# Decoder layer: self-attention, quantised cross product and block-sparse feed-forward

A Trainium2 kernel in raw Bass, and a series of changes to it. Each change is traced through the code, then its result is given.

The kernel runs eight token tiles, in two batches of four, through self-attention, a quantised product with the context, and a feed-forward part whose hidden units are picked as the first maximum of each block of 64. Most float32 operands are cut into a rounded part, written by ScalarE, and a remainder, written by VectorE or Pool, and TensorE multiplies the parts. The list `JOBS` numbers the TensorE jobs of the first phases; job n uses PSUM bank n % 6, and the counts in `mm_done` and `bank_free` follow that numbering. SBUF tensors are placed by hand in KB and share bytes over time, and each engine has its own stream, ordered against the others only by named semaphores. The feed-forward part runs over `NG` groups, the first `PLAIN` of them traced one by one and the rest mostly in hardware loops.

## The inputs

The reference program's inputs, by name, type and shape:

~~~text
x: float32 [2, 512, 1024]
ctx_4096: float32 [2, 1024, 1024]
L0_attn_Wqkv: float32 [1024, 768]
L0_attn_bqkv: float32 [768]
L0_attn_Wo: float32 [256, 1024]
L0_attn_bo: float32 [1024]
L0_xattn_x1_scale: float32 [1]
L0_xattn_x1_zp: float32 [1]
L0_xattn_x2_scale: float32 [1]
L0_xattn_x2_zp: float32 [1]
L0_ffn_c1_w: float32 [16, 1024]
L0_ffn_c2_w: float32 [3584, 16]
L0_ffn_w1: float32 [3584, 1024]
L0_ffn_w2t: float32 [3584, 1024]
~~~

## The kernel

This version passes the check below. Parts that the changes do not touch are left out, as marked.

~~~python
from contextlib import ExitStack
import concourse.bass as bass
from concourse import mybir
P = 128
F32 = mybir.dt.float32
F32R = mybir.dt.float32r
BF16 = mybir.dt.bfloat16
ALU = mybir.AluOpType
ACT = mybir.ActivationFunctionType
AX = mybir.AxisListType
KB = 1024
BANK = 512
U1_BANK = 4
RING = 6
EPS = 1e-5
WARM = 44
FLOOR = -2.0 ** 120
ROUND = 12582912.0
QMAX = 255.0
CENTRE = 128.0
def job_order():
    both = lambda kind, a: [(kind, a, 0), (kind, a, 1)]
    jobs = both("T1", 0) + both("T1", 1) + both("T1", 2) + [("V", 0, 0)] + both("T1", 3) + [("V", 0, 1)]
    jobs += [("Q", 0, 0), ("Q", 0, 1)] + both("T1", 4) + [("Q", 0, 2)] + both("T1", 5)
    jobs += [("Q", 0, 3)] + both("T1", 6) + both("T1", 7)
    jobs += [("S", 0, i) for i in range(4)]
    jobs += [("Q", 1, c) for c in range(4)] + both("V", 1)
    jobs += [("PT", 0, i) for i in range(4)] + [("S", 1, i) for i in range(4)] + both("O", 0)
    jobs += [("PT", 1, i) for i in range(4)]
    jobs += both("WO", 0) + both("WO", 1) + both("O", 1)
    for t in range(2, 6):
        jobs += both("WO", t)
    jobs += both("CB", 0) + both("WO", 6) + both("XA", 0) + both("WO", 7) + both("XA", 1) + both("CB", 1)
    for t in range(2, 7):
        jobs += both("XA", t)
    jobs += both("T3", 0) + both("T3", 1) + both("XA", 7)
    for t in range(2, 6):
        jobs += both("T3", t)
    jobs += [("U", 0)] + both("T3", 6) + both("T3", 7)
    return jobs
JOBS = job_order()
NJ = len(JOBS)
PLAIN = 2
FIRST_ORDER = [(0, 0), (1, 0), (0, 1), (1, 1)]
PLAIN_ORDER = [(0, 1), (1, 1), (0, 0), (1, 0)]
FAST_ORDER = [(0, 0), (0, 1), (1, 1), (1, 0)]
C_BANK = {(0, 0): 4, (0, 1): 2, (1, 1): 1, (1, 0): 0}
FIRST_C_BANK = {(0, 0): 5, (1, 0): 0, (0, 1): 2, (1, 1): 1}
FIRST_BANKS = [3, 4, 5, 0, 2, 1, 3, 4, 5, 0, 2, 1, 3, 4, 5, 0]
UNIT_BANKS = [5, 3, 4, 1, 2, 0, 5, 3, 4, 1, 2, 0, 5, 3, 4, 1]
SUMS = ("u2", "u4", "c11", "u7", "v22", "c12", "c22", "c21")
CHAINS = [(0, 0, 1), (0, 1, 1), (0, 2, 2), (0, 4, 4), (1, 0, 2), (1, 2, 2), (1, 4, 2), (1, 6, 2), (2, 0, 4), (2, 4, 2), (2, 6, 2)]
W_ORDER = (2, 0, 1)
HI_KINDS = ("T1", "Q", "V", "PT", "O", "T3")
def nth(*job):
    return JOBS.index(job)
def last_in(b):
    return max(n for n in range(NJ) if n % RING == b)
def nth_hi(*job):
    return sum(j[0] in HI_KINDS for j in JOBS[:nth(*job)])
def nth_chain(rnd, t):
    return next(n for n, (r, first, count) in enumerate(CHAINS) if r == rnd and first <= t < first + count)
def decoder_layer(nc, x_in, ctx_in, wqkv, bqk, bv, wo, bo, s1, z1, s2, z2, c1, c2, w1, w2, out):
    D = x_in.shape[2]
    NT = x_in.shape[0]
    NB = 2
    TB = NT // NB
    KD = D // P
    HD = wqkv.shape[3]
    DC = HD // P
    RANK = c1.shape[2]
    SLOTS = P // RANK
    BLK = 64
    NG = c2.shape[0]
    GH = c2.shape[2]
    GJ = GH // P
    SB = TB * P
    SCALE = 1.0 / 16.0
    assert (D, NT, HD, GH, SB, HD ** 0.5) == (1024, 8, 256, BANK // 2, BANK, 1 / SCALE)
    base = (nc.sbuf_base + 31) // 32 * 32
    def at(name, kb, shape, dt):
        t = nc.alloc_sbuf_tensor_at(name, shape, dt, offset=base + int(kb * KB))
        size = 2 if dt == BF16 else 4
        for d in shape[1:]:
            size *= d
        assert base + int(kb * KB) + size <= nc.sbuf_usable_end, name
        return t
# ... lines 88 to 106 left out
    Wo_hi = at("Wo_hi", 112, [P, DC, D], F32R)
    Wo_lo = at("Wo_lo", 120, [P, DC, D], F32R)
    q2_sum = [at(f"q2_sum{b}", kb, [P, D], F32R) for b, kb in enumerate((200, 88))]
    spread = at("spread", 152, [P, 2, D], BF16)
    ones_r = at("ones_r", 204, [P, P], F32R)
    corr = at("corr", 128, [P, NB, D], F32)
    q1 = at("q1", 136, [P, 4, D], BF16)
    q1T = at("q1T", 160, [P, 2, KD, P], BF16)
    xn3 = [at(f"xn3_{i}", kb, [P, D], F32) for i, kb in enumerate((112, 116, 144, 148))]
    c1_raw = at("c1_raw", 142, [P, KD, RANK], F32)
    c1_cut = at("c1_cut", 156, [P, KD, SLOTS, RANK], F32R)
    H = KD // 2
    T_hi = {n: at(f"T{n}_hi", 96 + 16 * i, [P, H, SB], F32R) for i, n in enumerate((1, 2, 4))}
    T_lo = {n: at(f"T{n}_lo", 104 + 16 * i, [P, H, SB], F32R) for i, n in enumerate((1, 2, 4))}
    h_hi = at("h_hi", 144, [P, GJ, NT * P], F32R)
    h_lo = at("h_lo", 152, [P, GJ, NT * P], F32R)
    w2_hi = at("w2_hi", 160, [P, GJ, D], F32R)
    w2_lo = at("w2_lo", 168, [P, GJ, D], F32R)
    lo_r11, lo_r12, lo_r21, lo_r22, cut_tmp, lo_A11, lo_S1, slot0, slot1, slot2 = (
        at(n, 176 + 2 * i, [P, H, P], F32R) for i, n in enumerate((
# ... lines 127 to 176 left out
    with ExitStack() as ctx:
        banks = ctx.enter_context(nc.psum_tensor("bank", [P, 8 * BANK], F32))
# ... lines 179 to 185 left out
        def sem(name):
            return ctx.enter_context(nc.semaphore(name))
# ... lines 188 to 244 left out
        A_lo_done = sem("A_lo_done")
        comb_done = sem("comb_done")
        w2_hi_done = sem("w2_hi_done")
        w2_lo_done = sem("w2_lo_done")
        T_summing = sem("T_summing")
        T_hi_done = sem("T_hi_done")
        T_lo_done = sem("T_lo_done")
        floor_ready = sem("floor_ready")
        c2_done = sem("c2_done")
        score_done = sem("score_done")
        pick_ready = sem("pick_ready")
        prod_done = sem("prod_done")
        p1_copied = sem("p1_copied")
        sum_done = sem("sum_done")
        hid_done = sem("hid_done")
        h_hi_done = sem("h_hi_done")
        h_lo_done = sem("h_lo_done")
        unit_done = sem("unit_done")
        unit_added = sem("unit_added")
        def job_bank(*job):
            return bank[nth(*job) % RING]
# ... lines 266 to 269 left out
        def on_act(rnd, t):
            return rnd == 2 or rnd == 1 and t < TB
        def nth_var(rnd, t):
            return t if rnd == 1 else TB + t
# ... lines 274 to 276 left out
        NU = 2 * NT
        PAIRS = NT // 2
# ... lines 279 to 282 left out
        def fast(g, per, n):
            return (g - PLAIN) * per + (n + 1)
        def summed(g, name):
            return fast(g, len(SUMS), SUMS.index(name))
# ... lines 287 to 296 left out
        def pair_order(g):
            swapped = isinstance(g, int) and 0 < g < PLAIN
            return (2, 3, 0, 1) if swapped else (0, 1, 2, 3)
        def unit_banks(g):
            return FIRST_BANKS if isinstance(g, int) and g == 0 else UNIT_BANKS
# ... lines 302 to 312 left out
        def _(sp):
# ... lines 314 to 357 left out
            def next_group(g, last):
# ... lines 359 to 361 left out
                if not last:
                    sp.wait_ge(c2_done, g + 2)
                    load_c2(g + 2)
                sp.wait_ge(unit_done, g * NU + NU)
# ... lines 366 to 381 left out
        def _(pool):
            nc.gpsimd.memset(id_f[:, :], 0.0).then_inc(ident_zeroed, 1)
            pool.wait_ge(ident_zeroed, 1)
            nc.gpsimd.affine_select(out=id_f[:, :], in_=id_f[:, :], compare_op=ALU.not_equal, fill=1.0,
                                    base=0, pattern=[[-1, P]], channel_multiplier=1).then_inc(ident_ready, 1)
            for n, i in enumerate(W_ORDER):
                for h in range(2):
# ... lines 389 to 393 left out
                    nc.gpsimd.tensor_tensor(W_lo[:, i, k, :], W_raw[:, i, k, :], W_hi[:, i, k, :].bitcast(F32),
                                            ALU.subtract).then_inc(W_lo_done, 1)
            pool.wait_ge(bias_loaded, 48)
            for t in range(NT):
                pool.wait_ge(normed, t + 1)
                nc.gpsimd.tensor_tensor(x[:, t, :], x[:, t, :], bo_b[:, :], ALU.add).then_inc(bo_added, 1)
            def add_q2(b, i):
                if i == 1:
                    if b == 0:
                        pool.wait_ge(bo_added, NT)
                    pool.wait_ge(q2_done, KD * (b + 1))
                else:
                    pool.wait_ge(summing, b * (KD - 2) + i - 1)
                add = q2_sum[b][:, :].bitcast(F32) if i > 1 else q2[b][:, 0, :]
                nc.gpsimd.tensor_tensor(q2_sum[b][:, :], add, q2[b][:, i, :],
                                        ALU.add).then_inc(q2_summed if i == KD - 1 else summing, 1)
            def cut_Wo():
                pool.wait_ge(Wo_hi_done, 1)
                nc.gpsimd.tensor_tensor(Wo_lo[:, :, :], Wo_raw[:, :, :], Wo_hi[:, :, :].bitcast(F32),
                                        ALU.subtract).then_inc(Wo_lo_done, 1)
            for i in range(NB * KD):
                pool.wait_ge(ctx_rounded, i + 1)
                if i == KD:
                    add_q2(0, 1)
                    add_q2(0, 2)
                    pool.wait_ge(mm_done, nth("Q", 1, 3) + 1)
                nc.gpsimd.tensor_scalar(q2[i // KD][:, i % KD, :], ctx_slot[i % 4], -(ROUND + CENTRE), 1.0,
                                        ALU.add, ALU.mult).then_inc(q2_done, 1)
                if i == KD + 3:
                    add_q2(0, 3)
            add_q2(0, 4)
            add_q2(0, 5)
            cut_Wo()
            add_q2(0, 6)
            add_q2(0, 7)
            pool.wait_ge(c1_hi_done, 1)
            odd = c1_cut[:, :, :, :].rearrange("p k (a s) r -> p k a s r", s=2)[:, :, :, 1, :]
            nc.gpsimd.tensor_tensor(odd, c1_wide.to_broadcast([P, KD, SLOTS // 2, RANK]), odd.bitcast(F32),
                                    ALU.subtract).then_inc(c1_done, 1)
            for i in range(1, KD):
                add_q2(1, i)
            def add_corr(t):
                pool.wait_ge(normed, NT + t + 1)
                pool.wait_ge(bank_free, nth("CB", t // TB, 1) + 1)
                nc.gpsimd.tensor_tensor(x[:, t, :], x[:, t, :], corr[:, t // TB, :], ALU.add).then_inc(corr_added, 1)
            def norm3(t):
                pool.wait_ge(rstd_ready, nth_chain(2, t) + 1)
                if t >= 4:
                    pool.wait_ge(mm_done, nth("T3", t - 4, 1) + 1)
                nc.gpsimd.tensor_scalar(xn3[t % 4][:, :], x[:, t, :], rstd[:, t:t + 1], nmr[:, t:t + 1], ALU.mult,
                                        ALU.add).then_inc(normed3, 1)
            def lo_A(g, i, raw, hi, lo):
                pool.wait_ge(A_hi_done, cuts_before(g) + (i + 1))
                nc.gpsimd.tensor_tensor(lo[:, :, :], raw[:, :, :], hi[:, :, :].bitcast(F32), ALU.subtract).then_inc(A_lo_done, 1)
            def lo_w2(g, j):
                pool.wait_ge(w2_hi_done, g * GJ + (j + 1))
                nc.gpsimd.tensor_tensor(w2_lo[:, j, :], w2_raw[:, j, :], w2_hi[:, j, :].bitcast(F32), ALU.subtract).then_inc(w2_lo_done, 1)
            def plain_lo(g, i):
                lo_A(g, i, raws[i], (slot0, slot1, slot2, cut_tmp)[i], (lo_A11, lo_r12, lo_r21, lo_r22)[i])
            steps = [0]
            def T_step(dst, a, b, op, half):
                k = slice(2 * half, 2 * half + 2)
                a, b = (v[:, k, :].bitcast(F32) for v in (a, b))
                nc.gpsimd.tensor_tensor(dst[:, k, :], a, b, op).then_inc(T_summing, 1)
                steps[0] += 1
                pool.wait_ge(T_summing, steps[0])
            def sum_T1(half):
                T_step(T_raw[1], B12[0], B11[0], ALU.subtract, half)
                T_step(T_raw[1], T_raw[1], B12[1], ALU.add, half)
                T_step(T_raw[1], T_raw[1], B11[1], ALU.subtract, half)
            def sum_T2(half):
                T_step(T_raw[2], B22[0], T_raw[1], ALU.subtract, half)
                T_step(T_raw[2], T_raw[2], B22[1], ALU.add, half)
            def sum_T4(half):
                T_step(T_raw[4], B21[0], T_raw[2], ALU.subtract, half)
                T_step(T_raw[4], T_raw[4], B21[1], ALU.add, half)
            def sum_T3(half):
                T_step(T3_part, B22[0], B12[0], ALU.subtract, half)
                T_step(T3_part, T3_part, B22[1], ALU.add, half)
                T_step(T_raw[3], T3_part, B12[1], ALU.subtract, half)
            def lo_T(n, half):
                pool.wait_ge(T_hi_done, 2 * (1, 2, 4, 3).index(n) + half + 1)
                k = slice(2 * half, 2 * half + 2)
                nc.gpsimd.tensor_tensor(T_lo[n][:, k, :], T_raw[n][:, k, :], T_hi[n][:, k, :].bitcast(F32),
                                        ALU.subtract).then_inc(T_lo_done, 1)
            plain_lo(0, 0)
            for t in range(NT):
                add_corr(t)
            nc.gpsimd.iota(order[:, :], pattern=[[-1, BLK]], base=BLK, channel_multiplier=0,
                           allow_small_or_imprecise_dtypes=True).then_inc(order_ready, 1)
            for t in range(6):
                norm3(t)
            for i in range(1, 4):
                plain_lo(0, i)
            for t in range(6, NT):
                norm3(t)
            lo_w2(0, 0)
            lo_w2(0, 1)
            pool.wait_ge(bank_free, NJ)
            pool.wait_ge(mm_done, nth("XA", NT - 1, 1) + 1)
            sum_T1(0)
            sum_T1(1)
            pool.wait_ge(u1_done, 1)
            sum_T2(0)
            sum_T2(1)
# ... lines 499 to 515 left out
            def combine(g, n, dst, a, b, op):
                nc.gpsimd.tensor_tensor(dst[:, :, :], a[:, :, :], b[:, :, :], op).then_inc(comb_done, 1)
                pool.wait_ge(comb_done, fast(g, 4, n))
            with pool.Fori(PLAIN, NG) as g:
# ... lines 520 to 536 left out
        def _(act):
            def roots(rnd, t):
                n = nth_chain(rnd, t)
                s = slice(t, t + CHAINS[n][2])
                if on_act(rnd, t):
                    act.wait_ge(var_done, nth_var(rnd, s.stop - 1) + 1)
                else:
                    act.wait_ge(mv_done, s.stop if rnd == 0 else NT + s.stop - TB)
                nc.scalar.activation(sdev[:, s], var[rnd][:, s] if on_act(rnd, t) else mv[:, s, 1], ACT.Sqrt, bias=eps,
                                     scale=4.0).then_inc(sdev_ready, 1)
# ... lines 547 to 553 left out
            def norm(rnd, t):
                act.wait_ge(rstd_ready, nth_chain(rnd, t) + 1)
                if rnd == 0 and t >= 2:
                    act.wait_ge(mm_done, nth("T1", t - 2, 1) + 1)
                if rnd == 1 and t < 2:
                    act.wait_ge(q2_done, 2 * KD - 1 + t)
                if rnd == 1 and t >= 2:
                    act.wait_ge(q1_done, t - 1)
                dst = xn[:, t % 2, :]
                mul, add = (qmul, qadd) if rnd == 1 else (rstd, nmr)
                func = ACT.Relu if rnd == 1 else ACT.Identity
                nc.scalar.activation(dst, x[:, t, :], func, bias=add[:, t:t + 1],
                                     scale=mul[:, t:t + 1]).then_inc(normed, 1)
            def hi_T(rnd, t, h):
                job = ("T1" if rnd == 0 else "T3", t, h)
                act.wait_ge(mm_done, nth(*job) + 1)
                nc.scalar.activation(
                    xT_hi[t // TB][:, 4 * h:4 * h + 4, (t % TB) * P:(t % TB + 1) * P],
                    job_bank(*job)[:, :].rearrange("p (k m) -> p k m", k=4), ACT.Copy).then_inc(hi_done, 1)
            def hi_W(i, h):
                act.wait_ge(W_loaded[i][h], 16)
                k = slice(h * KD // 2, (h + 1) * KD // 2)
                nc.scalar.activation(W_hi[:, i, k, :], W_raw[:, i, k, :], ACT.Copy).then_inc(W_hi_done, 1)
            def hi_Q(b, c):
                act.wait_ge(mm_done, nth("Q", b, c) + 1)
# ... lines 579 to 585 left out
            def hi_V(b, i):
                act.wait_ge(vbias_added, 2 * b + i + 1)
                if (b, i) == (0, 0):
                    for s, pv in enumerate(value_halves(0, 0)):
                        last = nc.scalar.activation(v_hi[0][:, s, :], pv, ACT.Copy)
                    last.then_inc(hi_done, 1)
                    return
                nc.scalar.activation(v_hi[b][:, 2 * i:2 * i + 2, :],
                                     job_bank("V", b, i)[:, :].rearrange("p (t d) -> p t d", t=2),
                                     ACT.Copy).then_inc(hi_done, 1)
            def exp(b, i):
                n = b * TB + i
# ... lines 598 to 602 left out
                nc.scalar.activation(probs[:, i, :], job_bank("S", b, i)[:, :], ACT.Exp, bias=nbias[:, n:n + 1],
                                     scale=SCALE, accum_out=psum_row[:, n:n + 1]).then_inc(exp_done, 1)
            def hi_PT(b, i):
                act.wait_ge(mm_done, nth("PT", b, i) + 1)
                nc.scalar.activation(pT_hi[:, :, i * P:(i + 1) * P],
                                     job_bank("PT", b, i)[:, :].rearrange("p (k m) -> p k m", k=TB),
                                     ACT.Copy).then_inc(hi_done, 1)
            def hi_O(b, c):
                act.wait_ge(mm_done, nth("O", b, c) + 1)
                nc.scalar.activation(oT_hi[b][:, c, :], job_bank("O", b, c)[:, :], ACT.Copy).then_inc(hi_done, 1)
            def scale_ctx(i):
                act.wait_ge(ctx_loaded[i % 4], 16 * (i // 4 + 1))
                nc.scalar.activation(ctx_slot[i % 4], ctx_slot[i % 4], ACT.Relu, bias=qp[:, 3:4],
                                     scale=inv2).then_inc(ctx_scaled, 1)
            def copy_q1T(t):
                act.wait_ge(q1T_done, t + 1)
                if t >= 2:
                    act.wait_ge(mm_done, nth("XA", t - 2, 1) + 1)
                nc.scalar.activation(q1T[:, t % 2, :, :], q1T_bank.rearrange("p (k m) -> p k m", k=KD),
                                     ACT.Copy).then_inc(q1T_copied, 1)
            def centre_q1(t):
                act.wait_ge(q1_rounded, t + 1)
                if t == 0:
                    act.wait_ge(uncentre_ready, 1)
                if t == 3:
                    act.wait_ge(c1_done, 1)
                if t >= 4:
                    act.wait_ge(q1T_done, t - 3)
                nc.scalar.activation(q1[:, t % 4, :], xn[:, t % 2, :], ACT.Identity, bias=uncentre, scale=1.0,
                                     accum_out=q1_sum[:, t:t + 1]).then_inc(q1_done, 1)
            def hi_A(g, i, src, slot):
                nc.scalar.activation(slot[:, :, :], src[:, :, :], ACT.Copy).then_inc(A_hi_done, 1)
            def plain_hi(g, i):
                if i == 0:
                    if g == 0:
                        act.wait_ge(mm_done, nth("O", 1, 1) + 1)
                    else:
                        act.wait_ge(hid_done, 4 * g)
                act.wait_ge(r_loaded[i], 16 * g + 16)
                hi_A(g, i, raws[i], (slot0, slot1, slot2, cut_tmp)[i])
            def hi_w2(g, j):
                act.wait_ge(w2_loaded[j], g * 16 + 16)
                if isinstance(g, int) and g == 0:
                    act.wait_ge(mm_done, nth("XA", NT - 1, 1) + 1)
                nc.scalar.activation(w2_hi[:, j, :], w2_raw[:, j, :], ACT.Copy).then_inc(w2_hi_done, 1)
            def hi_T_sum(n, half):
                act.wait_ge(T_summing, {1: 3, 2: 8, 4: 12, 3: 17}[n] + {1: 3, 2: 2, 4: 2, 3: 3}[n] * half)
                k = slice(2 * half, 2 * half + 2)
                nc.scalar.activation(T_hi[n][:, k, :], T_raw[n][:, k, :], ACT.Copy).then_inc(T_hi_done, 1)
            def copy_p1(g):
                act.wait_ge(prod_done, fast(g, 4, 0))
                nc.scalar.activation(p1, bank[0][:, :], ACT.Copy).then_inc(p1_copied, 1)
            def hi_u(b):
                if b == 0:
                    act.wait_ge(mm_done, nth("U", 0) + 1)
                else:
                    act.wait_ge(u1_done, 1)
                nc.scalar.activation(u_stack[:, b * SB:(b + 1) * SB], u_bank[b][:, :], ACT.Copy).then_inc(u_hi_done, 1)
            def hi_h(g, r, b):
                if isinstance(g, int) and g < PLAIN:
                    act.wait_ge(hid_done, 4 * g + c_order(g).index((r, b)) + 1)
                else:
                    act.wait_ge(sum_done, summed(g, f"c{r + 1}{b + 1}"))
                nc.scalar.activation(h_hi[:, r, b * SB:(b + 1) * SB], bank[c_bank(g, r, b)][:, :],
                                     ACT.Relu).then_inc(h_hi_done, 1)
            def both(f, *a):
                f(*a, 0)
                f(*a, 1)
# ... lines 671 to 705 left out
            for i in range(4):
                scale_ctx(i)
            for c in range(4):
                hi_Q(1, c)
                scale_ctx(2 * c + 4)
                scale_ctx(2 * c + 5)
            hi_V(1, 0)
            scale_ctx(12)
            scale_ctx(13)
            scale_ctx(14)
            hi_V(1, 1)
            act.wait_ge(mm_done, nth("V", 1, 1) + 1)
            act.dma_start(Wo_raw[:, :, :], wo).then_inc(Wo_loaded, 16)
            scale_ctx(15)
            for i in range(TB):
                hi_PT(0, i)
            act.wait_ge(Wo_loaded, 16)
            nc.scalar.activation(Wo_hi[:, :, :], Wo_raw[:, :, :], ACT.Copy).then_inc(Wo_hi_done, 1)
            for i in range(TB):
                exp(1, i)
            hi_O(0, 0)
            hi_O(0, 1)
            for i in range(TB):
                hi_PT(1, i)
            act.wait_ge(root_table, 1)
            nc.scalar.activation(eps_root, eps, ACT.Sqrt)
            act.wait_ge(c1_loaded, 16)
            nc.scalar.activation(c1_cut[:, :, :, :], c1_wide.to_broadcast([P, KD, SLOTS, RANK]),
                                 ACT.Copy).then_inc(c1_hi_done, 1)
            variance(1, 0)
            variance(1, 1)
# ... lines 737 to 753 left out
            roots(1, 4)
            variance(2, 0)
            copy_q1T(2)
            norm(1, 4)
            norm(1, 5)
            centre_q1(4)
            roots(1, 6)
            copy_q1T(3)
            centre_q1(5)
            norm(1, 6)
            copy_q1T(4)
            norm(1, 7)
            centre_q1(6)
            copy_q1T(5)
            variance(2, 1)
            centre_q1(7)
            variance(2, 2)
            copy_q1T(6)
            variance(2, 3)
            roots(2, 0)
# ... lines 774 to 786 left out
            plain_hi(0, 3)
            both(hi_T, 2, 4)
            both(hi_T, 2, 5)
            hi_u(0)
            both(hi_T, 2, 6)
            both(hi_T, 2, 7)
            hi_w2(0, 0)
            hi_w2(0, 1)
            hi_u(1)
            for c in FIRST_ORDER:
                hi_h(0, *c)
            for i in range(4):
                plain_hi(1, i)
            both(hi_T_sum, 1)
            both(hi_T_sum, 2)
            both(hi_T_sum, 4)
            hi_w2(1, 0)
            hi_w2(1, 1)
            for c in PLAIN_ORDER:
                hi_h(1, *c)
# ... lines 807 to 832 left out
        def _(dve):
            chained = [0]
            def link(ins, off=0):
                chained[0] += 1
                ins.then_inc(vec, 1)
                dve.wait_ge(vec, chained[0] + off)
            def free(ins):
                ins.then_inc(bank_free, 1)
            def stats_of(t, kind=None):
                for n in range(2):
                    if kind:
                        dve.wait_ge(bank_free, nth(kind, t, n) + 1)
                    ins = nc.vector.bn_stats(stats[:, t, 6 * n:6 * n + 6], x[:, t, n * BANK:(n + 1) * BANK])
                link(ins)
                nc.vector.bn_aggr(mv[:, t, :], stats[:, t, :]).then_inc(mv_done, 1)
            def mean_of(rnd, kind, t):
                dve.wait_ge(bank_free, nth(kind, t, 1) + 1)
                nc.vector.tensor_scalar(mean32[rnd][:, t:t + 1], row_sum[rnd][:, t:t + 1], -1.0 / (32 * D), None,
                                        ALU.mult).then_inc(mean_ready, 1)
            def norm_scale(rnd, t):
                n = nth_chain(rnd, t)
                s = slice(t, t + CHAINS[n][2])
# ... lines 855 to 871 left out
            def lo_T(rnd, t, halves=(0, 1)):
                for h in halves:
                    job = ("T1" if rnd == 0 else "T3", t, h)
                    dve.wait_ge(hi_done, nth_hi(*job) + 1)
                    k, m = slice(4 * h, 4 * h + 4), slice((t % TB) * P, (t % TB + 1) * P)
                    free(nc.vector.tensor_tensor(
                        xT_lo[t // TB][:, k, m], job_bank(*job)[:, :].rearrange("p (k m) -> p k m", k=4),
                        xT_hi[t // TB][:, k, m].bitcast(F32), ALU.subtract))
# ... lines 880 to 885 left out
            def lo_V(b, i):
                dve.wait_ge(mm_done, nth("V", b, i) + 1)
                if (b, i) == (0, 0):
                    for pv in value_halves(0, 0):
                        last = nc.vector.tensor_tensor(pv, pv, bv_b[:, :], ALU.add)
                    last.then_inc(vbias_added, 1)
                    dve.wait_ge(hi_done, nth_hi("V", 0, 0) + 1)
                    for s, pv in enumerate(value_halves(0, 0)):
                        last = nc.vector.tensor_tensor(v_lo[0][:, s, :], pv, v_hi[0][:, s, :].bitcast(F32), ALU.subtract)
                    free(last)
                    return
                pv = job_bank("V", b, i)[:, :].rearrange("p (t d) -> p t d", t=2)
                nc.vector.tensor_tensor(
                    pv, pv, bv_b[:, :].rearrange("p (o d) -> p o d", o=1).to_broadcast([P, 2, HD]),
                    ALU.add).then_inc(vbias_added, 1)
                dve.wait_ge(hi_done, nth_hi("V", b, i) + 1)
                free(nc.vector.tensor_tensor(v_lo[b][:, 2 * i:2 * i + 2, :], pv,
                                             v_hi[b][:, 2 * i:2 * i + 2, :].bitcast(F32), ALU.subtract))
            def maxima(b):
                for i in range(TB):
                    n = b * TB + i
                    dve.wait_ge(mm_done, nth("S", b, i) + 1)
                    link(nc.vector.reduce_max(smax[:, n:n + 1], job_bank("S", b, i)[:, :], AX.X))
                    nc.vector.tensor_scalar(nbias[:, n:n + 1], smax[:, n:n + 1], -SCALE, None,
                                            ALU.mult).then_inc(nbias_ready, 1)
            def inverse_sums(b):
                for i in range(TB):
                    n = b * TB + i
                    dve.wait_ge(exp_done, n + 1)
                    free(nc.vector.reciprocal(pinv[:, n:n + 1], psum_row[:, n:n + 1]))
            def lo_PT(b, i):
                dve.wait_ge(hi_done, nth_hi("PT", b, i) + 1)
                m = slice(i * P, (i + 1) * P)
                free(nc.vector.tensor_tensor(pT_lo[:, :, m],
                                             job_bank("PT", b, i)[:, :].rearrange("p (k m) -> p k m", k=TB),
                                             pT_hi[:, :, m].bitcast(F32), ALU.subtract))
            def lo_O(b, c):
                dve.wait_ge(hi_done, nth_hi("O", b, c) + 1)
                free(nc.vector.tensor_tensor(oT_lo[b][:, c, :], job_bank("O", b, c)[:, :],
                                             oT_hi[b][:, c, :].bitcast(F32), ALU.subtract))
            def add_WO(t):
                dve.wait_ge(bo_added, t + 1)
                dve.wait_ge(mm_done, nth("WO", t, 1) + 1)
                if on_act(1, t):
                    nc.vector.scalar_tensor_tensor(x[:, t, :], job_pair("WO", t), pinv[:, t:t + 1], x[:, t, :], ALU.mult,
# ... lines 931 to 935 left out
            def round_ctx(i):
                r = ctx_slot[i % 4]
                dve.wait_ge(ctx_scaled, i + 1)
                nc.vector.tensor_scalar(r, r, QMAX, ROUND, ALU.min, ALU.add).then_inc(ctx_rounded, 1)
            def round_q1(t):
                r = xn[:, t % 2, :]
                dve.wait_ge(normed, NT + t + 1)
                nc.vector.tensor_scalar(r, r, QMAX, ROUND, ALU.min, ALU.add).then_inc(q1_rounded, 1)
            def copy_CB(b):
                for n in range(2):
                    dve.wait_ge(mm_done, nth("CB", b, n) + 1)
                    free(nc.vector.tensor_scalar(corr[:, b, n * BANK:(n + 1) * BANK], job_bank("CB", b, n)[:, :],
                                                 cs, None, ALU.mult))
            def row_biases():
                dve.wait_ge(q1_done, NT)
                nc.vector.tensor_scalar(rowbias[:, :], q1_sum[:, :], rb_mul, rb_add, ALU.mult,
                                        ALU.add).then_inc(rowbias_ready, 1)
            def add_XA(t):
                dve.wait_ge(corr_added, t + 1)
                dve.wait_ge(mm_done, nth("XA", t, 1) + 1)
                nc.vector.scalar_tensor_tensor(x[:, t, :], job_pair("XA", t), s12, x[:, t, :], ALU.mult, ALU.add,
                                               accum_out=row_sum[2][:, t:t + 1]).then_inc(bank_free, 2)
                mean_of(2, "XA", t)
            def lo_u(b):
                dve.wait_ge(u_hi_done, b + 1)
                for q in (1, 3):
                    quarter = slice(32 * q, 32 * q + 32)
                    lo = u_stack[quarter, b * SB:(b + 1) * SB]
                    ins = nc.vector.tensor_tensor(lo, u_bank[b][quarter, :], lo.bitcast(F32), ALU.subtract)
                    if q == 3 and b == 0:
                        free(ins)
                    else:
                        ins.then_inc(u_stacked, 1)
            def cut_c2(g, off=0):
                dve.wait_ge(c2_loaded, g * (16 * SLOTS) + 16 * SLOTS)
                half = slice(P // 2, P)
                link(nc.vector.tensor_copy(c2_stack[:, :], c2_raw[:, :]), off)
                nc.vector.tensor_tensor(c2_stack[half, :], c2_raw[half, :], c2_stack[half, :].bitcast(F32),
                                        ALU.subtract).then_inc(c2_done, 1)
            def pick_first(g, n, off=0):
                i = pair_order(g)[n]
                sc = score_bank[n % 2][:, :].rearrange("p (b w) -> p b w", w=BLK)
                pk = pick[:, 2 * i:2 * i + 2, :].rearrange("p t (b w) -> p (t b) w", w=BLK)
                wide = [P, BANK // BLK, BLK]
                od = order[:, :].rearrange("p (o w) -> p o w", o=1).to_broadcast(wide)
                top = bmax[:, :].rearrange("p (b o) -> p b o", o=1).to_broadcast(wide)
                first = cmax[:, :].rearrange("p (b o) -> p b o", o=1).to_broadcast(wide)
                dve.wait_ge(score_done, g * PAIRS + (n + 1))
                link(nc.vector.tensor_reduce(bmax[:, :], sc, AX.X, ALU.max), off)
                link(nc.vector.tensor_tensor(sc, sc, top, ALU.is_equal), off)
                link(nc.vector.tensor_tensor(sc, sc, od, ALU.mult), off)
                link(nc.vector.tensor_reduce(cmax[:, :], sc, AX.X, ALU.max), off)
                nc.vector.tensor_tensor(pk, sc, first, ALU.not_equal).then_inc(pick_ready, 1)
            def lo_h(g, r, b):
                dve.wait_ge(h_hi_done, g * 4 + (c_order(g).index((r, b)) + 1))
                s = slice(b * SB, (b + 1) * SB)
                nc.vector.scalar_tensor_tensor(h_lo[:, r, s], bank[c_bank(g, r, b)][:, :], 0.0,
                                               h_hi[:, r, s].bitcast(F32), ALU.max, ALU.subtract).then_inc(h_lo_done, 1)
            def add_sum(dst, src, part):
                return nc.vector.tensor_tensor(dst, bank[src][:, :], part, ALU.add).then_inc(sum_done, 1)
# ... lines 996 to 1000 left out
            def make_u4(g):
                add_sum(u4, 2, u2)
# ... lines 1003 to 1080 left out
            for i in range(4):
                round_ctx(i)
            for c in range(4):
                lo_Q(1, c)
                round_ctx(2 * c + 4)
                round_ctx(2 * c + 5)
            lo_V(1, 0)
            round_ctx(12)
            round_ctx(13)
            round_ctx(14)
            lo_V(1, 1)
            round_ctx(15)
            nc.vector.tensor_scalar(ones_r[:, :], id_f[:, :], 0.0, 1.0, ALU.mult, ALU.add).then_inc(ones_r_ready, 1)
            for i in range(TB):
                lo_PT(0, i)
            maxima(1)
            inverse_sums(1)
            lo_O(0, 0)
            lo_O(0, 1)
            for i in range(TB):
                lo_PT(1, i)
            add_WO(0)
            add_WO(1)
            lo_O(1, 0)
# ... lines 1105 to 1117 left out
            stats_of(5, "WO")
            add_WO(6)
            add_XA(0)
            norm_scale(1, 4)
            add_WO(7)
            stats_of(6, "WO")
            round_q1(4)
            stats_of(7, "WO")
            round_q1(5)
            norm_scale(1, 6)
            add_XA(1)
            copy_CB(1)
            round_q1(6)
            add_XA(2)
            round_q1(7)
            add_XA(3)
            add_XA(4)
            add_XA(5)
            norm_scale(2, 0)
            add_XA(6)
            norm_scale(2, 4)
            lo_T(2, 0)
            lo_T(2, 1)
            add_XA(7)
            lo_T(2, 2)
            lo_T(2, 3)
            norm_scale(2, 6)
            lo_T(2, 4)
            lo_T(2, 5)
            lo_u(0)
            cut_c2(0)
            dve.wait_ge(order_ready, 1)
            pick_first(0, 0)
            lo_T(2, 6)
            lo_T(2, 7)
            dve.wait_ge(q1T_done, NT)
            nc.vector.tensor_scalar(floor_b[:, :], id_f[:, :], FLOOR, None, ALU.mult).then_inc(floor_ready, 1)
            pick_first(0, 1)
            lo_u(1)
            lo_h(0, 0, 0)
            lo_h(0, 1, 0)
            pick_first(0, 2)
            pick_first(0, 3)
            dve.wait_ge(score_done, PAIRS)
            cut_c2(1)
            row_biases()
            lo_h(0, 0, 1)
            lo_h(0, 1, 1)
            def unit_sums(g, off=0):
                pick_first(g + 1, 0, off)
                for p in range(4):
                    add_unit(g, p)
                pick_first(g + 1, 1, off)
                for p in range(4, NU):
                    add_unit(g, p)
                pick_first(g + 1, 2, off)
                pick_first(g + 1, 3, off)
# ... lines 1175 to 1188 left out
            for g in range(1, PLAIN):
                unit_sums(g - 1)
                dve.wait_ge(score_done, g * PAIRS + PAIRS)
                cut_c2(g + 1)
                for c in PLAIN_ORDER:
# ... lines 1194 to 1198 left out
            with dve.Fori(PLAIN, NG - 1) as g:
                off = (g - PLAIN) * links
                dve.wait_ge(score_done, g * PAIRS + PAIRS)
                cut_c2(g + 1, off)
                fast_rest(g)
# ... lines 1204 to 1210 left out
        def _(pe):
# ... lines 1212 to 1215 left out
            def made(*job):
                pe.wait_ge(bank_free, nth(*job) + 1)
            def split_mm(dst, pairs, between=lambda n: None, open_ended=False):
                for n, ((ah, al), (bh, bl)) in enumerate(pairs):
                    between(n)
# ... lines 1221 to 1263 left out
            def project_qk(b, c):
# ... lines 1265 to 1268 left out
                split_mm(job_bank("Q", b, c)[:, :],
                         [((W_hi[:, c // DC, k, m], W_lo[:, c // DC, k, m]), (xT_hi[b][:, k, :], xT_lo[b][:, k, :]))
                          for k in range(KD)]).then_inc(mm_done, 1)
            def project_v(b, i, halfway=lambda: None):
                take_bank("V", b, i)
                def second_half(n):
# ... lines 1275 to 1322 left out
            def column_sums(b):
                pe.wait_ge(ones_r_ready, 1)
                pe.wait_ge(q2_summed, b + 1)
                for n in range(2):
                    take_bank("CB", b, n)
                    nc.tensor.matmul(job_bank("CB", b, n)[:, :], ones_r[:, :], q2_sum[b][:, n * BANK:(n + 1) * BANK],
                                     start=True, stop=True).then_inc(mm_done, 1)
            def transpose_q1(t):
                pe.wait_ge(q1_done, t + 1)
                if t > 0:
                    pe.wait_ge(q1T_copied, t)
                for k in range(KD):
                    last = nc.tensor.transpose(q1T_bank[:, k * P:(k + 1) * P], q1[:, t % 4, k * P:(k + 1) * P],
                                               id_b[:, :])
                last.then_inc(q1T_done, 1)
            def quantised_product(t):
                pe.wait_ge(q1T_copied, t + 1)
                if t == 0:
                    pe.wait_ge(q2_done, KD)
                if t == TB:
                    pe.wait_ge(q2_done, 2 * KD)
                for n in range(2):
                    take_bank("XA", t, n)
                    for k in range(KD):
                        last = nc.tensor.matmul(job_bank("XA", t, n)[:, :], q1T[:, t % 2, k, :],
                                                q2[t // TB][:, k, n * BANK:(n + 1) * BANK],
                                                start=k == 0, stop=k == KD - 1)
                    last.then_inc(mm_done, 1)
            def rank_projection(b, between=lambda n: None):
                if b == 0:
                    take_bank("U", 0)
# ... lines 1354 to 1356 left out
                if b == 0:
                    pe.wait_ge(c1_done, 1)
                for k in range(KD):
                    between(k)
# ... lines 1361 to 1365 left out
            def score_pair(g, n):
                if n == 0:
                    pe.wait_ge(c2_done, g + 1)
                if isinstance(g, int) and g == 0:
                    if n == 0:
# ... lines 1371 to 1376 left out
                else:
                    pe.wait_ge(pick_ready, g * PAIRS + (n - 1))
                for s in range(2):
                    t = 2 * pair_order(g)[n] + s
                    last = nc.tensor.matmul(score_bank[n % 2][:, s * GH:(s + 1) * GH], u_stack[:, t * P:(t + 1) * P],
                                            c2_stack[:, :], start=True, stop=True)
                last.then_inc(score_done, 1)
            def product(dst, hi, lo, B, first, closed=False, between=lambda n: None):
                B_hi, B_lo = B
                for k in range(H):
# ... lines 1387 to 1391 left out
            def hidden_mask(g, r, b, alone=False):
                pe.wait_ge(pick_ready, g * PAIRS + (pair_order(g).index(2 * b + 1) + 1))
                for i in range(TB):
                    last = nc.tensor.matmul(bank[c_bank(g, r, b)][:, i * P:(i + 1) * P],
# ... lines 1396 to 1562 left out
def kernel(x, ctx_4096, L0_attn_Wqkv, L0_attn_bqkv, L0_attn_Wo, L0_attn_bo, L0_xattn_x1_scale, L0_xattn_x1_zp,
# ... lines 1564 to 1569 left out
    B, S, D = x.shape
    HD = D // 4
# ... lines 1572 to 1591 left out
    args = [nc.dram_tensor(n, a.shape, mybir.dt.from_np(a.dtype), kind="ExternalInput").ap() for n, a in arrays.items()]
    out = nc.dram_tensor("out", (nt, P, D), F32, kind="ExternalOutput").ap()
# ... lines 1594 to 1597 left out
~~~

## The check

Each version is built for the chip and then run in the instruction-level simulator with its race detector on. The run must end, and the outputs must be finite and agree with the reference within bounds. A version can fail by a data race (a PSUM bank conflict among them), a semaphore race, a deadlock, NaN or inf, wrong values, a read of memory that it has not written, or a refusal by the build. The simulator fills memory that was never written with NaN and refuses most reads of bytes that still belong to an earlier tile.

## Change 1, to the kernel above

~~~diff
--- before.py
+++ after.py
@@ -27,11 +27,9 @@
     jobs += [("Q", 1, c) for c in range(4)] + both("V", 1)
     jobs += [("PT", 0, i) for i in range(4)] + [("S", 1, i) for i in range(4)] + both("O", 0)
     jobs += [("PT", 1, i) for i in range(4)]
-    jobs += both("WO", 0) + both("WO", 1) + both("O", 1)
-    for t in range(2, 6):
-        jobs += both("WO", t)
-    jobs += both("CB", 0) + both("WO", 6) + both("XA", 0) + both("WO", 7) + both("XA", 1) + both("CB", 1)
-    for t in range(2, 7):
+    jobs += both("WO", 0) + both("WO", 1) + both("WO", 2) + both("O", 1) + both("WO", 3) + both("CB", 0)
+    jobs += both("WO", 4) + both("WO", 5) + both("CB", 1) + both("WO", 6) + both("WO", 7)
+    for t in range(7):
         jobs += both("XA", t)
     jobs += both("T3", 0) + both("T3", 1) + both("XA", 7)
     for t in range(2, 6):
@@ -49,7 +47,7 @@
 FIRST_BANKS = [3, 4, 5, 0, 2, 1, 3, 4, 5, 0, 2, 1, 3, 4, 5, 0]
 UNIT_BANKS = [5, 3, 4, 1, 2, 0, 5, 3, 4, 1, 2, 0, 5, 3, 4, 1]
 SUMS = ("u2", "u4", "c11", "u7", "v22", "c12", "c22", "c21")
-CHAINS = [(0, 0, 1), (0, 1, 1), (0, 2, 2), (0, 4, 4), (1, 0, 2), (1, 2, 2), (1, 4, 2), (1, 6, 2), (2, 0, 4), (2, 4, 2), (2, 6, 2)]
+CHAINS = [(0, 0, 1), (0, 1, 1), (0, 2, 2), (0, 4, 4), (1, 0, 4), (1, 4, 2), (1, 6, 2), (2, 0, 4), (2, 4, 2), (2, 6, 2)]
 W_ORDER = (2, 0, 1)
 HI_KINDS = ("T1", "Q", "V", "PT", "O", "T3")
 def nth(*job):
@@ -113,8 +111,8 @@
     q1 = at("q1", 136, [P, 4, D], BF16)
     q1T = at("q1T", 160, [P, 2, KD, P], BF16)
     xn3 = [at(f"xn3_{i}", kb, [P, D], F32) for i, kb in enumerate((112, 116, 144, 148))]
-    c1_raw = at("c1_raw", 142, [P, KD, RANK], F32)
-    c1_cut = at("c1_cut", 156, [P, KD, SLOTS, RANK], F32R)
+    c1_raw = at("c1_raw", 120, [P, KD, RANK], F32)
+    c1_cut = at("c1_cut", 121, [P, KD, SLOTS, RANK], F32R)
     H = KD // 2
     T_hi = {n: at(f"T{n}_hi", 96 + 16 * i, [P, H, SB], F32R) for i, n in enumerate((1, 2, 4))}
     T_lo = {n: at(f"T{n}_lo", 104 + 16 * i, [P, H, SB], F32R) for i, n in enumerate((1, 2, 4))}
@@ -251,6 +249,7 @@
         T_lo_done = sem("T_lo_done")
         floor_ready = sem("floor_ready")
         c2_done = sem("c2_done")
+        c2_hi_done = sem("c2_hi_done")
         score_done = sem("score_done")
         pick_ready = sem("pick_ready")
         prod_done = sem("prod_done")
@@ -421,7 +420,8 @@
                                         ALU.add, ALU.mult).then_inc(q2_done, 1)
                 if i == KD + 3:
                     add_q2(0, 3)
-            add_q2(0, 4)
+                if i == KD + 5:
+                    add_q2(0, 4)
             add_q2(0, 5)
             cut_Wo()
             add_q2(0, 6)
@@ -712,13 +712,15 @@
             hi_V(1, 0)
             scale_ctx(12)
             scale_ctx(13)
-            scale_ctx(14)
             hi_V(1, 1)
             act.wait_ge(mm_done, nth("V", 1, 1) + 1)
             act.dma_start(Wo_raw[:, :, :], wo).then_inc(Wo_loaded, 16)
+            hi_PT(0, 0)
+            hi_PT(0, 1)
+            scale_ctx(14)
+            hi_PT(0, 2)
+            hi_PT(0, 3)
             scale_ctx(15)
-            for i in range(TB):
-                hi_PT(0, i)
             act.wait_ge(Wo_loaded, 16)
             nc.scalar.activation(Wo_hi[:, :, :], Wo_raw[:, :, :], ACT.Copy).then_inc(Wo_hi_done, 1)
             for i in range(TB):
@@ -760,8 +762,8 @@
             roots(1, 6)
             copy_q1T(3)
             centre_q1(5)
+            copy_q1T(4)
             norm(1, 6)
-            copy_q1T(4)
             norm(1, 7)
             centre_q1(6)
             copy_q1T(5)
@@ -793,8 +795,13 @@
             hi_w2(0, 0)
             hi_w2(0, 1)
             hi_u(1)
-            for c in FIRST_ORDER:
-                hi_h(0, *c)
+            hi_h(0, *FIRST_ORDER[0])
+            hi_h(0, *FIRST_ORDER[1])
+            act.wait_ge(c2_loaded, 2 * 16 * SLOTS)
+            act.wait_ge(score_done, PAIRS)
+            nc.scalar.activation(c2_stack[:, :], c2_raw[:, :], ACT.Copy).then_inc(c2_hi_done, 1)
+            hi_h(0, *FIRST_ORDER[2])
+            hi_h(0, *FIRST_ORDER[3])
             for i in range(4):
                 plain_hi(1, i)
             both(hi_T_sum, 1)
@@ -972,6 +979,11 @@
                 link(nc.vector.tensor_copy(c2_stack[:, :], c2_raw[:, :]), off)
                 nc.vector.tensor_tensor(c2_stack[half, :], c2_raw[half, :], c2_stack[half, :].bitcast(F32),
                                         ALU.subtract).then_inc(c2_done, 1)
+            def late_c2():
+                half = slice(P // 2, P)
+                dve.wait_ge(c2_hi_done, 1)
+                nc.vector.tensor_tensor(c2_stack[half, :], c2_raw[half, :], c2_stack[half, :].bitcast(F32),
+                                        ALU.subtract).then_inc(c2_done, 1)
             def pick_first(g, n, off=0):
                 i = pair_order(g)[n]
                 sc = score_bank[n % 2][:, :].rearrange("p (b w) -> p b w", w=BLK)
@@ -1087,12 +1099,14 @@
             lo_V(1, 0)
             round_ctx(12)
             round_ctx(13)
+            lo_V(1, 1)
+            lo_PT(0, 0)
+            lo_PT(0, 1)
             round_ctx(14)
-            lo_V(1, 1)
+            lo_PT(0, 2)
+            lo_PT(0, 3)
             round_ctx(15)
             nc.vector.tensor_scalar(ones_r[:, :], id_f[:, :], 0.0, 1.0, ALU.mult, ALU.add).then_inc(ones_r_ready, 1)
-            for i in range(TB):
-                lo_PT(0, i)
             maxima(1)
             inverse_sums(1)
             lo_O(0, 0)
@@ -1124,16 +1138,16 @@
             round_q1(4)
             stats_of(7, "WO")
             round_q1(5)
+            add_XA(1)
             norm_scale(1, 6)
-            add_XA(1)
             copy_CB(1)
             round_q1(6)
             add_XA(2)
             round_q1(7)
             add_XA(3)
             add_XA(4)
+            norm_scale(2, 0)
             add_XA(5)
-            norm_scale(2, 0)
             add_XA(6)
             norm_scale(2, 4)
             lo_T(2, 0)
@@ -1146,6 +1160,7 @@
             lo_T(2, 5)
             lo_u(0)
             cut_c2(0)
+            row_biases()
             dve.wait_ge(order_ready, 1)
             pick_first(0, 0)
             lo_T(2, 6)
@@ -1159,8 +1174,7 @@
             pick_first(0, 2)
             pick_first(0, 3)
             dve.wait_ge(score_done, PAIRS)
-            cut_c2(1)
-            row_biases()
+            late_c2()
             lo_h(0, 0, 1)
             lo_h(0, 1, 1)
             def unit_sums(g, off=0):
~~~

The change reorders `JOBS`, merges two entries of `CHAINS`, moves `c1_raw` and `c1_cut`, copies one `c2_stack` on ScalarE, and reorders several calls. Two things are to be checked: whether the engines issue and free jobs in the order that `mm_done` and `bank_free` counts take from `JOBS`, and whether `Wo_lo` is fully read before `c1_raw` and `c1_cut` are written.

`JOBS` now puts CB 1 at 62 and 63, WO 7 at 66 and 67, and XA 0 at 68 and 69. VectorE's stream still has `add_XA(0)` before `add_WO(7)` and `copy_CB(1)`. Inside `add_XA(0)`, `mean_of` waits for `bank_free` >= 70, while at most 66 jobs are freed by then. VectorE would stop there at the latest.

`Wo_lo` covers 120 to 128 KB; `c1_raw` now starts at 120 and `c1_cut` at 121. `cut_Wo` writes `Wo_lo` after `Wo_hi_done` >= 1, which ScalarE raises ahead of its own wait on `c1_loaded`, so this write does not follow the load of `c1_raw`.

The load does not follow the life of `Wo_lo` either. The diff leaves its wait alone, and a wait through WO 7 would have stalled the kernel above, where XA 0 precedes WO 7 and needs `q1` that ScalarE centres behind `c1_loaded`. A load that waited for `cut_Wo` could still overwrite `Wo_lo` ahead of WO 7's reads, and one that does not leaves the two writes to the same bytes unordered; either is a data race. `Wo_lo` is cut before the first WO product, so this is met before the stop.

Verdict: it fails with a data race.

Result: the version failed with a data race.

~~~text
RaceCondition: Single-core race (core 0)
WRITE(Wo_lo_82) without proper synchronization with prior op WRITE(c1_raw_94) that updates c1_loaded to 16, but this WRITE only waited on c1_loaded >= 0. The prior op is SDMA packets on HWDGE queue of SP (qSPDynamicHW) engines 0,1,2,3,4,5,6,7,8,9,10,11,12,13,14,15 (#37 on engine 0).
Prior Instruction I-210 :  SP DMACopy wait:S[mm_done]>=32 out=[dt.float32@c1_raw_94_set:[[128, 128], [1, 128]]] in=[dt.float32@c1_set:[[128, 128], [1, 128]]] queue=qSPDynamicHW mode=Copy oob_is_err=True cce_op=AluOpType.bypass single_packet=False ant_dge_precooked=True  update:S[c1_loaded]+=16
[cut]
~~~

## Change 2, to the kernel above

~~~diff
--- before.py
+++ after.py
@@ -251,6 +251,7 @@
         T_lo_done = sem("T_lo_done")
         floor_ready = sem("floor_ready")
         c2_done = sem("c2_done")
+        c2_hi_done = sem("c2_hi_done")
         score_done = sem("score_done")
         pick_ready = sem("pick_ready")
         prod_done = sem("prod_done")
@@ -421,7 +422,8 @@
                                         ALU.add, ALU.mult).then_inc(q2_done, 1)
                 if i == KD + 3:
                     add_q2(0, 3)
-            add_q2(0, 4)
+                if i == KD + 5:
+                    add_q2(0, 4)
             add_q2(0, 5)
             cut_Wo()
             add_q2(0, 6)
@@ -712,13 +714,15 @@
             hi_V(1, 0)
             scale_ctx(12)
             scale_ctx(13)
-            scale_ctx(14)
             hi_V(1, 1)
             act.wait_ge(mm_done, nth("V", 1, 1) + 1)
             act.dma_start(Wo_raw[:, :, :], wo).then_inc(Wo_loaded, 16)
+            hi_PT(0, 0)
+            hi_PT(0, 1)
+            scale_ctx(14)
+            hi_PT(0, 2)
+            hi_PT(0, 3)
             scale_ctx(15)
-            for i in range(TB):
-                hi_PT(0, i)
             act.wait_ge(Wo_loaded, 16)
             nc.scalar.activation(Wo_hi[:, :, :], Wo_raw[:, :, :], ACT.Copy).then_inc(Wo_hi_done, 1)
             for i in range(TB):
@@ -760,8 +764,8 @@
             roots(1, 6)
             copy_q1T(3)
             centre_q1(5)
+            copy_q1T(4)
             norm(1, 6)
-            copy_q1T(4)
             norm(1, 7)
             centre_q1(6)
             copy_q1T(5)
@@ -793,8 +797,13 @@
             hi_w2(0, 0)
             hi_w2(0, 1)
             hi_u(1)
-            for c in FIRST_ORDER:
-                hi_h(0, *c)
+            hi_h(0, *FIRST_ORDER[0])
+            hi_h(0, *FIRST_ORDER[1])
+            act.wait_ge(c2_loaded, 2 * 16 * SLOTS)
+            act.wait_ge(score_done, PAIRS)
+            nc.scalar.activation(c2_stack[:, :], c2_raw[:, :], ACT.Copy).then_inc(c2_hi_done, 1)
+            hi_h(0, *FIRST_ORDER[2])
+            hi_h(0, *FIRST_ORDER[3])
             for i in range(4):
                 plain_hi(1, i)
             both(hi_T_sum, 1)
@@ -972,6 +981,11 @@
                 link(nc.vector.tensor_copy(c2_stack[:, :], c2_raw[:, :]), off)
                 nc.vector.tensor_tensor(c2_stack[half, :], c2_raw[half, :], c2_stack[half, :].bitcast(F32),
                                         ALU.subtract).then_inc(c2_done, 1)
+            def late_c2():
+                half = slice(P // 2, P)
+                dve.wait_ge(c2_hi_done, 1)
+                nc.vector.tensor_tensor(c2_stack[half, :], c2_raw[half, :], c2_stack[half, :].bitcast(F32),
+                                        ALU.subtract).then_inc(c2_done, 1)
             def pick_first(g, n, off=0):
                 i = pair_order(g)[n]
                 sc = score_bank[n % 2][:, :].rearrange("p (b w) -> p b w", w=BLK)
@@ -1087,12 +1101,14 @@
             lo_V(1, 0)
             round_ctx(12)
             round_ctx(13)
+            lo_V(1, 1)
+            lo_PT(0, 0)
+            lo_PT(0, 1)
             round_ctx(14)
-            lo_V(1, 1)
+            lo_PT(0, 2)
+            lo_PT(0, 3)
             round_ctx(15)
             nc.vector.tensor_scalar(ones_r[:, :], id_f[:, :], 0.0, 1.0, ALU.mult, ALU.add).then_inc(ones_r_ready, 1)
-            for i in range(TB):
-                lo_PT(0, i)
             maxima(1)
             inverse_sums(1)
             lo_O(0, 0)
@@ -1124,16 +1140,16 @@
             round_q1(4)
             stats_of(7, "WO")
             round_q1(5)
+            add_XA(1)
             norm_scale(1, 6)
-            add_XA(1)
             copy_CB(1)
             round_q1(6)
             add_XA(2)
             round_q1(7)
             add_XA(3)
             add_XA(4)
+            norm_scale(2, 0)
             add_XA(5)
-            norm_scale(2, 0)
             add_XA(6)
             norm_scale(2, 4)
             lo_T(2, 0)
@@ -1146,6 +1162,7 @@
             lo_T(2, 5)
             lo_u(0)
             cut_c2(0)
+            row_biases()
             dve.wait_ge(order_ready, 1)
             pick_first(0, 0)
             lo_T(2, 6)
@@ -1159,8 +1176,7 @@
             pick_first(0, 2)
             pick_first(0, 3)
             dve.wait_ge(score_done, PAIRS)
-            cut_c2(1)
-            row_biases()
+            late_c2()
             lo_h(0, 0, 1)
             lo_h(0, 1, 1)
             def unit_sums(g, off=0):
~~~

The change splits the second `c2_stack` cut between a ScalarE copy and `late_c2`, runs `row_biases` earlier, and reorders several calls on Pool, ScalarE and VectorE. Two things are to be checked: whether `score_done`, `c2_hi_done` and `c2_done` order every access to `c2_stack` and `c2_raw`, and whether the reordered `hi_PT`, `scale_ctx`, `lo_PT`, `round_ctx` and `copy_q1T` calls wait on one another without a cycle.

ScalarE's copy rewrites `c2_stack` after `c2_loaded` >= 2 * 16 * `SLOTS`, when both loads have landed, and `score_done` >= 4. Matmuls complete in program order, as the Trainium skill's TensorE page states, so group 0's reads are over. `late_c2()` waits for `c2_hi_done` >= 1, rewrites partitions 64 to 127 and raises `c2_done` to 2. `score_pair(1, 0)` waits for 2, and so does SP before group 2's `load_c2`. The copy follows the two `hi_h` calls that VectorE needs ahead of `late_c2()`.

ScalarE runs `hi_V(1, 1)`, `hi_PT` 0 and 1, `scale_ctx(14)`, `hi_PT` 2 and 3, `scale_ctx(15)`; VectorE runs the `lo_` and `round_ctx` partners in that same order. PT 0 takes jobs 32 to 35, whose banks held Q 1 and were freed by `lo_Q`.

`copy_q1T(4)` needs `centre_q1(4)`, `copy_q1T(3)` and XA 2, which needs `copy_q1T(2)`; all three calls precede it on ScalarE. `row_biases()` needs `centre_q1(7)`, which ScalarE issues before the `hi_T(2, 5)` halves that `lo_T(2, 5)` has awaited. On Pool, `add_q2(0, 4)` needs `summing` >= 3, which `add_q2(0, 3)` raises two rounds earlier. `add_XA(1)` needs nothing from `norm_scale(1, 6)`, and `norm_scale(2, 0)` needs `roots(2, 0)`, which does not need `add_XA(5)`. Every wait is met.

Verdict: it passes the check.

Result: the version passed the check.

## Change 3, on top of change 2

~~~diff
--- before.py
+++ after.py
@@ -1162,13 +1162,12 @@
             lo_T(2, 5)
             lo_u(0)
             cut_c2(0)
-            row_biases()
-            dve.wait_ge(order_ready, 1)
-            pick_first(0, 0)
             lo_T(2, 6)
             lo_T(2, 7)
             dve.wait_ge(q1T_done, NT)
             nc.vector.tensor_scalar(floor_b[:, :], id_f[:, :], FLOOR, None, ALU.mult).then_inc(floor_ready, 1)
+            dve.wait_ge(order_ready, 1)
+            pick_first(0, 0)
             pick_first(0, 1)
             lo_u(1)
             lo_h(0, 0, 0)
@@ -1176,7 +1175,7 @@
             pick_first(0, 2)
             pick_first(0, 3)
             dve.wait_ge(score_done, PAIRS)
-            late_c2()
+            cut_c2(1)
             lo_h(0, 0, 1)
             lo_h(0, 1, 1)
             def unit_sums(g, off=0):
@@ -1351,7 +1350,7 @@
                     last = nc.tensor.transpose(q1T_bank[:, k * P:(k + 1) * P], q1[:, t % 4, k * P:(k + 1) * P],
                                                id_b[:, :])
                 last.then_inc(q1T_done, 1)
-            def quantised_product(t):
+            def quantised_product(t, halfway=lambda: None):
                 pe.wait_ge(q1T_copied, t + 1)
                 if t == 0:
                     pe.wait_ge(q2_done, KD)
~~~

The change moves `pick_first(0, 0)` after the `floor_b` write, removes the `row_biases()` call, replaces `late_c2()` with `cut_c2(1)`, and gives `quantised_product` an unused argument. Two things are to be checked: whether ScalarE's copy into `c2_stack` is ordered against the accesses of `cut_c2(1)` and the next load of `c2_raw`, and whether `rowbias` is written and `rowbias_ready` incremented before their use.

ScalarE still copies `c2_raw` into all of `c2_stack` after `hi_h(0, *FIRST_ORDER[1])` and raises `c2_hi_done`. In the version it starts from, `late_c2()` waited for that count. `cut_c2(1)` waits only for `c2_loaded` >= 2 * 16 * `SLOTS` and opens with its own `tensor_copy` over all of `c2_stack`.

Ahead of it VectorE has taken `score_done` >= 4, which TensorE raises and which also releases ScalarE's copy, and the `h_hi_done` wait of `lo_h(0, 1, 0)`, met by the `hi_h` just before that copy. The next `h_hi_done` wait is in `lo_h(0, 0, 1)`, after `cut_c2(1)`. Two engines therefore write the same bytes unordered. If ScalarE lands last, rounded values replace the remainders in partitions 64 to 127. `c2_done` = 2 also lets SP refill `c2_raw` while ScalarE may still read it.

`row_biases()` writes `rowbias` and raises `rowbias_ready`, and its call is gone. The kernel above calls it only after `cut_c2(1)`, so no step up to there needs it. The data race on `c2_stack` is met first.

Verdict: it fails with a data race.

Result: the version failed with a data race.

~~~text
RaceCondition: Single-core race (core 0)
WRITE(c2_stack_131) without proper synchronization with prior op WRITE(c2_stack_131) which is Activation instruction #157, but this WRITE is only synchronized with Activation instructions through #156.
Prior Instruction I-990 : ACT Activation wait:S[score_done]>=4 out=[dt.float32r@c2_stack_131_set:[[256, 128], [1, 256]]] in=[dt.float32@c2_raw_130_set:[[256, 128], [1, 256]], 0, 1, 0] func=ActivationFunctionType.Copy  update:S[c2_hi_done]++1
Current Instruction I-1669 : DVE TensorCopy wait:S[c2_loaded]>=256 out=[dt.float32r@c2_stack_131_set:[[256, 128], [1, 256]]] in=[dt.float32@c2_raw_130_set:[[256, 128], [1, 256]]]  update:S[vec]++1
~~~
